# A change to a kernel

A Trainium2 kernel in raw Bass. Each change is traced through the code before it is run; then its result is given, and at the end why.

## The inputs

From the reference program:

~~~python
kernel_name = 'mk_decoder_postln_d1_seqx_r2_0c94f0'
~~~

The reference program's inputs, by name, type and shape:

~~~text
x: float32 [8, 1024, 512]
ctx_2048: float32 [8, 64, 1024]
mask_BxS2_if0: int32 [8, 64]
L0_attn_proj_mat: float32 [32, 128]
L0_attn_Wq: float32 [512, 512]
L0_attn_bq: float32 [512]
L0_attn_Wk: float32 [512, 512]
L0_attn_bk: float32 [512]
L0_attn_Wv: float32 [512, 512]
L0_attn_bv: float32 [512]
L0_attn_Wo: float32 [512, 512]
L0_attn_bo: float32 [512]
L0_xattn_W_in: float32 [512, 512]
L0_xattn_b_in: float32 [512]
L0_xattn_g_res: float32 [512]
L0_xattn_g_init: float32 [1024]
L0_ffn_weight: float32 [512, 512]
L0_ffn_bias: float32 [512]
~~~

## The kernel

This version passes the check below. Parts that the changes do not touch are left out, as marked.

~~~python
from contextlib import ExitStack
import numpy as np
import concourse.bass as bass
from concourse import mybir
from concourse.alu_op_type import AluOpType as ALU
F32 = mybir.dt.float32
F32R = mybir.dt.float32r
BF16 = mybir.dt.bfloat16
I32 = mybir.dt.int32
ACT = mybir.ActivationFunctionType
AX_X = mybir.AxisListType.X
P = 128
BATCH, SEQ, D = 8, 1024, 512
HEADS, DH, MAP = 16, 32, 128
PATCHES, DCTX = 64, 1024
KD = D // P
CHUNK = 512
TPC = CHUNK // P
CHUNKS = SEQ // CHUNK
HPG = P // DH
GROUPS = HEADS // HPG
UNIT = 1024
KPAIRS = CHUNKS * GROUPS
PAIRS_A = 2 * KPAIRS
START = 11
HALVES = 2
TPH = TPC // HALVES
ROW = D + 1
RMS_COL = D
LN_EPS = 1e-5
RMS_EPS = 1e-5
ROUND = 12582912.0
TWO_PI = float(np.nextafter(np.float32(2 * np.pi), np.float32(0)))
HALF_PI = float(np.float32(np.pi / 2))
TURNS = 1.0 / (2 * np.pi * np.sqrt(DH))
BLOCK = 32
FP6_MAX = 7.5
SCALE_MIN = 1e-30
NBLK = D // BLOCK
FP6_ROUND = 1.5 * 2.0 ** 20
EXPONENT = 0x7F800000
MAGNITUDE = 0x7FFFFFFF
NEVER = 2.0 ** 20
class Order:
    def __init__(self, steps, left, tail=None, first=None, added=()):
        self.full = {s: n for n, s in enumerate(steps)}
        self.first = {s: n for n, s in enumerate(s for s in first or steps if s not in left and s in self.full)}
        self.tail = {s: n for n, s in enumerate(s for s in tail or steps if (s in left and s in self.full) or s in added)}
        self.n, self.left, self.left_over = len(steps), len(self.tail) - len(added), left
    def place(self, mode, step, back=0):
        if back:
            return self.first[step] - self.n
        if mode == "first":
            return self.first[step]
        if mode == "tail":
            return self.tail[step] - self.left
        return self.full[step] - self.left
    def of(self, mode, step, by):
        return self.place(mode, step, back=by in self.left_over and step not in self.left_over)
    def at(self, i, mode, step, back=0):
        return i * self.n + self.place(mode, step, back)
    def ring(self, mode, step, depth):
        assert self.n % depth == 0
        return self.place(mode, step) % depth
def wait(eng, sem, value):
    if isinstance(value, int) and value <= 0:
        return
    eng.wait_ge(sem, value)
def attention_steps():
    K = lambda c, g: ("k", c, g)
    Q = lambda c, g: ("q", c, g)
    V = lambda c, t: ("v", c, t)
    W = lambda c, t: ("wo", c, t)
# ... lines 74 to 76 left out
    cos = lambda w: ("cos", w)
# ... lines 78 to 80 left out
    after = {
        11: [sin(11), Q(1, 1), cos(11), norm(1, 0), norm(1, 1), V(0, 0), out(10)],
        12: [sin(12), Q(1, 2), cos(12), V(0, 1), out(11)],
        13: [sin(13), Q(1, 3), cos(13), W(0, 0), W(0, 1), out(12)],
        14: [sin(14), K(0, 0), cos(14), W(0, 2), W(0, 3), stats(0), out(13)],
        15: [sin(15), K(0, 1), cos(15), V(0, 2), norm(0, 0), out(14), norm(0, 1)],
# ... lines 87 to 101 left out
    turn = steps.index(V(0, 0))
# ... lines 103 to 105 left out
    after = {
        0: [V(0, 0), sin(0), K(0, 2), ("halves", "q"), cos(0), V(0, 1)],
        1: [sin(1), K(0, 3), cos(1), V(0, 2), V(0, 3), V(1, 0), kv(0)],
        2: [sin(2), K(1, 0), cos(2), V(1, 1), kv(1)],
    }
# ... lines 111 to 114 left out
    after = {
        12: [sin(12), Q(1, 2), cos(12), out(11)],
        13: [sin(13), Q(1, 3), cos(13), W(0, 0), out(12)],
        14: [sin(14), cos(14), W(0, 1), W(0, 2), wf(0), out(13)],
        15: [sin(15), cos(15), W(0, 3), stats(0), wf(1), out(14), wf(2), out(15), wf(3), norm(0, 0), norm(0, 1), ("ends",), W(1, 0),
             ("repeats",), W(1, 1), W(1, 2), W(1, 3), stats(1), norm(1, 0), norm(1, 1)],
# ... lines 121 to 125 left out
def attention(nc, x, xT, WqT, bq, WkT, bk, WvT, bv, WoT, bo, proj, eye, lens, triangle, WinT, g_res, Wf,
# ... lines 127 to 129 left out
    GEMM = ("k", "q", "v", "wo", "kvt", "wf")
# ... lines 131 to 136 left out
    with ctx:
        sb = lambda name, shape, dt=F32: ctx.enter_context(nc.sbuf_tensor(name, shape, dt))
        ps = lambda name, shape: ctx.enter_context(nc.psum_tensor(name, shape, F32))
        sem = lambda name: ctx.enter_context(nc.semaphore(name))
# ... lines 141 to 148 left out
        half_power = sb("half_power", [P, 2, TPC])
        eps = sb("eps", [P, 2, TPC])
# ... lines 151 to 163 left out
        res = sb("res", [P, TPC, ROW])
        stats = sb("stats", [P, TPC, 6])
        moments = sb("moments", [P, TPC, 2])
        counted = sb("counted", [P, 1])
        ln = sb("ln", [P, 6, TPC])
# ... lines 169 to 171 left out
        bank = [ps(f"bank{r}", [P, D]) for r in range(2)]
        xt_loaded = sem("xt_loaded")
        x_loaded = [sem(f"x_loaded{h}") for h in range(HALVES)]
        stored = [sem("stored0"), kept.stored]
        split_hi, x_split = sem("split_hi"), sem("x_split")
        x_biased = sem("x_biased")
        out_done, out_free = sem("out_done"), sem("out_free")
        product_done, bank_free, hi_ready = sem("product_done"), sem("bank_free"), sem("hi_ready")
        phase_ready, rounded, frac_ready = sem("phase_ready"), sem("rounded"), sem("frac_ready")
        sin_done, fold_ready = sem("sin_done"), sem("fold_ready")
        feat_ready, feat_used = sem("feat_ready"), sem("feat_used")
        kv_saved = sem("kv_saved")
        summed, stats_done, moments_done = sem("summed"), sem("stats_done"), sem("moments_done")
        ln_step, normed_ready = sem("ln_step"), sem("normed_ready")
        in_rows = lambda a: a[:].rearrange("p a b -> p (a b)").rearrange("p (k o) -> p k o", k=KD)
        stage = {"v": in_rows(feat[3]), "k": in_rows(feat[1]), "q": in_rows(feat[2]), "o": res[:, :, 0:D]}
        scratch = sb("scratch", [P, 2, D])
        pstage = scratch[:, 0, 0:MAP]
        w_in = {m: sem(f"w{m}_in") for m in "vkqo"}
        bias_in, const_in, zeroed, proj_in, scaled = sem("bias_in"), sem("const_in"), sem("zeroed"), sem("proj_in"), sem("scaled")
        w_hi_done = {m: sem(f"w{m}_hi_done") for m in "vkqo"}
        x_part_in, k_part_in = [sem(f"x_part_in{n}") for n in range(KD)], [sem(f"k_part_in{n}") for n in range(KD)]
        x_part_hi, x_part_lo = sem("x_part_hi"), sem("x_part_lo")
        w_split = {m: sem(f"w{m}_split") for m in "vkqo"}
        proj_hi_done, proj_split = sem("proj_hi_done"), sem("proj_split")
# ... lines 197 to 213 left out
        per_block = lambda a, n: a[:, n, :].unsqueeze(2).to_broadcast([P, NBLK, BLOCK])
        PEAKS, ROUNDED, MOVED = 3, lambda n: 5 + 4 * n, lambda n: KD + 5 * n
        bias_loads = [(bv_all[:], bv.rearrange("(a n) -> a n", a=1).to_broadcast([P, D])), (bias["k"][:], bk), (bias["q"][:], bq)]
        const_loads = [(ident[:], eye), (bo_all[:], bo.rearrange("(a n) -> a n", a=1).to_broadcast([P, D])),
                       (g_res_col[:], g_res), (lens_i[:], lens), (triangle_sb[:], triangle), (kept.decay[:], decay)]
        const_loads += [(kept.patch_of_row[h * PATCHES:(h + 1) * PATCHES, :], places[1:PATCHES + 1].rearrange("(p a) -> p a", a=1))
                        for h in range(P // PATCHES)]
        BIASES, CONSTS = 16 * len(bias_loads), 16 * len(const_loads)
        xT_v = xT.rearrange("(k p) (c t) -> c p k t", p=P, t=CHUNK)
        x_v = x.rearrange("(c l p) d -> c p l d", p=P, l=TPC)
        normed_v = normed.rearrange("(c l p) d -> c p l d", p=P, l=TPC)
        LAST = BATCH
        LN_STEPS = 8
        in_half = lambda h: slice(h * TPH, h * TPH + TPH)
        first_uses = {mode: [next(s for s in order if s[0] in ("k", "v") and s[1] == c) for c in range(CHUNKS)]
                      for mode, order in (("first", first), ("loop", steps))}
        first_uses["tail"], first_uses["last"] = [], first_uses["loop"]
        def att_parts(c, g, mode):
            if mode == "tail" and c == 1:
                return xt_hi[0][:, g, :], xt_lo[0][:, g, :]
            return (spare_hi, spare_lo) if c == 1 and g == 0 else (att_hi[:, g, :], att_lo[:, g, :])
        def batch_of(i, step):
            return i - 1 if step in left else i
        def steps_of(mode):
            return {"tail": tail, "first": first, "loop": steps, "last": steps}[mode]
        block = ctx.enter_context(nc.Block())
        @block.sync
        def _(sp):
            def load_xt(k):
                sp.wait_ge(x_split, k)
                sp.dma_start(kept.xt_raw[:], xT_v[k]).then_inc(xt_loaded, 16)
            def load_x(k):
                if isinstance(k, int) and k == 0:
                    sp.wait_ge(w_split["o"], KD)
                for h in range(HALVES):
                    wait(sp, stored[h], 16 * k)
                    sp.dma_start(res[:, in_half(h), 0:D], x_v[k][:, in_half(h), :]).then_inc(x_loaded[h], 16)
            def store(k, last=False):
                for h in range(HALVES):
                    sp.wait_ge(normed_ready, HALVES * k + h + 1)
                    sp.dma_start(normed_v[k][:, in_half(h), :], res[:, in_half(h), :]).then_inc(kept.stored if last else stored[h], 16)
            def batch(i, mode):
                if mode == "first":
                    wk_v = WkT.rearrange("(k p) o -> p k o", p=P)
                    for n in range(KD):
                        sp.dma_start(kept.xt_raw[:, n, :], xT_v[0][:, n, :]).then_inc(x_part_in[n], 16)
                        sp.dma_start(stage["k"][:, n, :], wk_v[:, n, :]).then_inc(k_part_in[n], 16)
                    sp.wait_ge(zeroed, 1)
                    for r in range(HPG):
                        sp.dma_start(scratch[DH * r:DH * r + DH, 0, 0:MAP], proj).then_inc(proj_in, 16)
                    for m, w in (("v", WvT), ("q", WqT), ("o", WoT)):
# ... lines 265 to 307 left out
        def _(pool):
            def split(own, c, i, mode):
                k = 2 * own + c
                pool.wait_ge(xt_loaded, 16 * k)
                if not (isinstance(own, int) and own == 0):
                    pool.wait_ge(product_done, order.at(i, mode, ("q", c, GROUPS - 1)) + 1)
                for n in range(KD):
                    last = pool.tensor_tensor(xt_hi[c][:, n, :], kept.xt_raw[:, n, :], zero[:].to_broadcast([P, CHUNK]), ALU.add)
                last.then_inc(split_hi, 1)
                pool.wait_ge(split_hi, k)
                for n in range(KD):
                    last = pool.tensor_tensor(xt_lo[c][:, n, :], kept.xt_raw[:, n, :], xt_hi[c][:, n, :].bitcast(F32), ALU.subtract)
                last.then_inc(x_split, 1)
            def add_bias(k):
                if isinstance(k, int) and k == 0:
                    pool.wait_ge(const_in, CONSTS)
                for h in range(HALVES):
                    pool.wait_ge(x_loaded[h], 16 * (k + 1))
                    for t in range(h * TPH, h * TPH + TPH):
                        last = pool.tensor_tensor(res[:, t, 0:D], res[:, t, 0:D], bo_all[:], ALU.add)
                    last.then_inc(x_biased, 1)
            def powers(k, last=False):
                var = moments[:, :, 1]
                shifted, rstd, vr, square, inv, scale = (ln[:, n, :] for n in range(6))
                base = k * LN_STEPS
                def step(n, instruction):
                    instruction.then_inc(ln_step, 1)
                    pool.wait_ge(ln_step, base + n)
                pool.wait_ge(moments_done, k + 1)
                step(1, pool.tensor_tensor(shifted, var, eps[:, 0, :], ALU.add))
                step(2, pool.tensor_tensor(rstd, shifted, half_power[:, 0, :], ALU.pow))
                step(3, pool.tensor_tensor(vr, var, rstd, ALU.mult))
                step(4, pool.tensor_tensor(square, vr, rstd, ALU.mult))
                step(5, pool.tensor_tensor(shifted, square, eps[:, 1, :], ALU.add))
                step(6, pool.tensor_tensor(inv, shifted, half_power[:, 0, :], ALU.pow))
                step(7, pool.tensor_tensor(scale, rstd, inv, ALU.mult))
                if last:
                    for h in range(HALVES):
                        pool.wait_ge(stored[h], 16 * k)
                pool.tensor_tensor(res[:, :, RMS_COL:RMS_COL + 1].rearrange("p t o -> p (t o)"), shifted,
                                   half_power[:, 1, :], ALU.pow).then_inc(ln_step, 1)
            def add_last_bias():
                pool.wait_ge(x_last_in, 16)
                for h in range(HALVES):
                    for t in range(h * TPH, h * TPH + TPH):
                        last = pool.tensor_tensor(x_last[:, t, :], x_last[:, t, :], bo_all[:], ALU.add)
                    last.then_inc(x_biased, 1)
            def quantise_weight():
                pool.wait_ge(wf_step, PEAKS)
                for n in range(KD):
                    pool.tensor_tensor(row_blocks(wf_grid[:, n, :]), row_blocks(wf_grid[:, n, :]), per_block(winv, n), ALU.mult).then_inc(wf_moved, 1)
                for n in range(KD):
                    pool.wait_ge(wf_step, ROUNDED(n))
                    pool.wait_ge(wf_moved, MOVED(n))
                    pool.tensor_tensor(wq, wf_grid[:, n, :], wround, ALU.add).then_inc(wf_moved, 1)
                    pool.wait_ge(wf_moved, MOVED(n) + 1)
                    pool.tensor_tensor(wq, wq, wround, ALU.subtract).then_inc(wf_moved, 1)
                    pool.wait_ge(wf_moved, MOVED(n) + 2)
                    pool.tensor_tensor(wf_grid[:, n, :], wq, wf_grid[:, n, :], ALU.subtract).then_inc(wf_moved, 1)
                    pool.wait_ge(wf_step, ROUNDED(n) + 2)
                    pool.tensor_tensor(wq, wq, wf_grid[:, n, :], ALU.subtract).then_inc(wf_moved, 1)
                    pool.wait_ge(wf_moved, MOVED(n) + 4)
                    pool.tensor_tensor(row_blocks(wf_grid[:, n, :]), row_blocks(wq), per_block(wscale, n), ALU.mult).then_inc(wf_moved, 1)
                pool.wait_ge(wf_moved, MOVED(KD))
            def residual_weight(i):
                pool.wait_ge(win_in, 16)
                pool.wait_ge(product_done, order.at(i, "last", ("k", CHUNKS - 1, GROUPS - 1)) + 1)
                for n in range(KD):
                    pool.tensor_tensor(win_stage[:, n, :], win_stage[:, n, :], g_res_col[:, n:n + 1].to_broadcast([P, D]), ALU.mult).then_inc(win_scaled, 1)
                for n in range(KD):
                    pool.wait_ge(win_scaled, n + 1)
                    pool.tensor_tensor(whi["k"][:, n, :], win_stage[:, n, :], zero[:].to_broadcast([P, D]), ALU.add).then_inc(win_hi_done, 1)
                for n in range(KD):
                    pool.wait_ge(win_hi_done, n + 1)
                    pool.tensor_tensor(wlo["k"][:, n, :], win_stage[:, n, :], whi["k"][:, n, :].bitcast(F32), ALU.subtract).then_inc(win_split, 1)
            def batch(i, mode):
                if mode == "first":
                    split(0, 1, 0, mode)
                    split(1, 0, 0, mode)
                    add_bias(0)
                    return
                if mode == "tail":
                    add_last_bias()
                    residual_weight(i - 1)
                    powers(2 * i - 2)
                    powers(2 * i - 1, last=True)
                    return
                split(i, 1, i, mode)
                powers(2 * i - 2)
                add_bias(2 * i - 1)
                if mode != "last":
                    split(i + 1, 0, i, mode)
                else:
                    quantise_weight()
                powers(2 * i - 1)
                add_bias(2 * i)
            pool.wait_ge(zeroed, 1)
            batch(0, "first")
            with pool.Fori(1, LAST - 1) as i:
                batch(i, "loop")
            batch(LAST - 1, "last")
            batch(LAST, "tail")
        @block.tensor
        def _(pe):
            def product(out, left_hi, left_lo, right_hi, right_lo, in_parts=False):
                for n in range(KD):
                    if in_parts:
                        pe.wait_ge(x_split if n == KD - 1 else x_part_lo, 1 if n == KD - 1 else n + 1)
                        pe.wait_ge(w_split["k"], n + 1)
                    pe.matmul(out, left_hi(n), right_hi(n), start=(n == 0), stop=False)
                    pe.matmul(out, left_hi(n), right_lo(n), start=False, stop=False)
                    last = pe.matmul(out, left_lo(n), right_hi(n), start=False, stop=(n == KD - 1))
                return last
            def key_phases(hi, lo):
                for t in range(TPC):
                    tok = slice(t * P, t * P + P)
                    for n, (st, pr) in enumerate(((hi, proj_hi), (lo, proj_hi), (hi, proj_lo))):
                        for h in range(HPG):
                            rows = slice(DH * h, DH * h + DH)
                            last = pe.matmul(phases[:, h, tok], st[rows, tok], pr[rows, :], start=(n == 0), stop=(n == 2))
                return last
            def query_phases(hi, lo):
                for n, (st, pr) in enumerate(((hi, proj_hi), (lo, proj_hi), (hi, proj_lo))):
                    for h in range(HPG):
                        rows = slice(DH * h, DH * h + DH)
                        last = pe.matmul(phases[:, h, :], pr[rows, :], st[rows, :], start=(n == 0), stop=(n == 2))
                return last
            def batch(i, mode):
                def freed(*places):
                    wait(pe, bank_free, i * order.n + max(places) + 1)
                for s in steps_of(mode):
                    kind, own = s[0], batch_of(i, s)
# ... lines 440 to 465 left out
                    elif kind == "phase":
                        w = s[1]
                        freed(order.of(mode, gemm_of(w), s))
                        wait(pe, frac_ready, 2 * (PAIRS_A * own + w))
                        fill = key_phases if w < KPAIRS else query_phases
                        fill(stack_hi[w % 2], stack_lo[w % 2]).then_inc(phase_ready, 1)
                    elif kind == "kv":
                        w = s[1]
                        c, g = w // GROUPS, w % GROUPS
                        if w == 0:
                            wait(pe, kv_saved, 2 * i)
                            if mode != "first":
                                pe.wait_ge(out_free, out_order.at(i, mode, ("out", PAIRS_A - 1)) + 1)
# ... lines 479 to 498 left out
                    elif kind == "out":
# ... lines 500 to 502 left out
                        if w < KPAIRS + len(out_part):
                            freed(order.place(mode, ("kvt", w - KPAIRS)))
                            pe.wait_ge(kv_saved, 2 * own + w - KPAIRS + 1)
                        wait(pe, out_free, out_order.at(i, mode, s) - len(out_part) + 1)
                        b = out_part[w % len(out_part)]
                        for half in range(2):
# ... lines 509 to 540 left out
        def _(act):
            def batch(i, mode):
                for s in steps_of(mode):
# ... lines 544 to 566 left out
                    elif kind == "sin":
                        w, own = s[1], batch_of(i, s)
                        for p in range(2):
                            f = feat[2 * (w % 2) + p]
                            act.wait_ge(frac_ready, 2 * (PAIRS_A * own + w) + p + 1)
                            act.activation(f[:, 1, :], f[:, 0, :], ACT.Sin, scale=-TWO_PI).then_inc(sin_done, 1)
                    elif kind == "cos":
                        w, own = s[1], batch_of(i, s)
                        for p in range(2):
                            f = feat[2 * (w % 2) + p]
                            act.wait_ge(fold_ready, 2 * (PAIRS_A * own + w) + p + 1)
                            act.activation(f[:, 0, :], f[:, 0, :], ACT.Sin, scale=-TWO_PI, bias=HALF_PI).then_inc(feat_ready, 1)
                    elif kind in ("k", "q"):
                        _, c, g = s
                        b = bank[order.ring(mode, s, 2)]
                        w = (0 if kind == "k" else KPAIRS) + c * GROUPS + g
                        act.wait_ge(product_done, order.at(i, mode, s) + 1)
                        wait(act, phase_ready, PAIRS_A * batch_of(i, s) + w - 1)
                        act.activation(stack_hi[w % 2][:], b[:], ACT.Identity, bias=bias[kind][:, g:g + 1]).then_inc(hi_ready, 1)
                    elif kind == "out":
# ... lines 587 to 608 left out
        def _(dve):
            def low_parts(m):
                for n in range(KD):
                    if m == "k":
                        dve.wait_ge(x_part_hi, n + 1)
                        last = dve.tensor_tensor(xt_lo[0][:, n, :], kept.xt_raw[:, n, :], xt_hi[0][:, n, :].bitcast(F32), ALU.subtract)
                        last.then_inc(x_split if n == KD - 1 else x_part_lo, 1)
                    dve.wait_ge(w_hi_done[m], n + 1)
                    dve.tensor_tensor(wlo[m][:, n, :], stage[m][:, n, :], whi[m][:, n, :].bitcast(F32), ALU.subtract).then_inc(w_split[m], 1)
            def weight_peaks():
                dve.wait_ge(wf_in, 16)
                dve.tensor_reduce(wscale[:], in_blocks(wf_grid), AX_X, ALU.max, apply_absolute_value=True).then_inc(wf_step, 1)
                dve.wait_ge(wf_step, 1)
                dve.tensor_scalar(wscale[:], wscale[:], 1.0 / FP6_MAX, SCALE_MIN, ALU.mult, ALU.max).then_inc(wf_step, 1)
                dve.wait_ge(wf_step, 2)
                dve.reciprocal(winv[:], wscale[:]).then_inc(wf_step, 1)
            def weight_steps(n):
                dve.wait_ge(wf_moved, n + 1)
                dve.wait_ge(wf_step, ROUNDED(n) - 2)
                dve.tensor_scalar(wround.bitcast(I32), wf_grid[:, n, :].bitcast(I32), EXPONENT, None, ALU.bitwise_and).then_inc(wf_step, 1)
                dve.wait_ge(wf_step, ROUNDED(n) - 1)
                dve.tensor_scalar(wround, wround, 1.0, FP6_ROUND, ALU.max, ALU.mult).then_inc(wf_step, 1)
            def weight_ties(n):
                dve.wait_ge(wf_moved, MOVED(n) + 3)
                dve.scalar_tensor_tensor(wf_grid[:, n, :], wround, 2.0 ** -4 / FP6_ROUND, wf_grid[:, n, :], ALU.mult, ALU.is_equal).then_inc(wf_step, 1)
                dve.wait_ge(wf_step, ROUNDED(n) + 1)
                dve.scalar_tensor_tensor(wf_grid[:, n, :], wround, 2.0 ** -3 / FP6_ROUND, wf_grid[:, n, :], ALU.mult, ALU.mult).then_inc(wf_step, 1)
            def batch(i, mode):
                for s in steps_of(mode):
                    if mode == "first" and s == ("phase", 3):
                        dve.wait_ge(w_in["o"], 16)
                        dve.tensor_copy(whi["o"][:], stage["o"]).then_inc(w_hi_done["o"], 1)
                        dve.wait_ge(w_hi_done["o"], 1)
                        dve.tensor_tensor(wlo["o"][:], stage["o"], whi["o"][:].bitcast(F32), ALU.subtract).then_inc(w_split["o"], KD)
                    if s[0] == "halves":
                        low_parts(s[1])
                    if mode == "last" and s == ("cos", 3):
                        weight_peaks()
                    elif mode == "last" and s == ("cos", 4):
                        weight_steps(0)
                    elif mode == "last" and s[0] == "cos" and 5 <= s[1] <= 8:
                        weight_ties(s[1] - 5)
                        if s[1] < 8:
                            weight_steps(s[1] - 4)
                    kind, own = s[0], batch_of(i, s)
                    if kind in GEMM:
                        n = order.at(i, mode, s)
                        b = bank[order.ring(mode, s, 2)]
                    if kind == "phase":
                        w = s[1]
                        for p in range(2):
                            f = feat[2 * (w % 2) + p]
                            dve.wait_ge(rounded, 2 * (PAIRS_A * own + w) + p + 1)
                            dve.scalar_tensor_tensor(f[:, 0, :], f[:, 0, :], ROUND, phases[:, 2 * p:2 * p + 2, :].rearrange("p h n -> p (h n)"),
                                                     ALU.subtract, ALU.subtract).then_inc(frac_ready, 1)
                    elif kind == "sin":
# ... lines 665 to 670 left out
                    elif kind in ("k", "q"):
# ... lines 672 to 674 left out
                        dve.scalar_tensor_tensor(stack_lo[w % 2][:], b[:], bias[kind][:, g:g + 1], stack_hi[w % 2][:].bitcast(F32),
                                                 ALU.add, ALU.subtract).then_inc(bank_free, 1)
                    elif kind == "v":
                        _, c, t = s
                        dve.wait_ge(product_done, n + 1)
                        if mode != "first":
                            dve.wait_ge(feat_used, KPAIRS * (i - 1) + GROUPS * c + GROUPS)
                        dve.tensor_tensor(v[c][:, t, :], b[:], bv_all[:], ALU.add).then_inc(bank_free, 1)
                    elif kind == "kvsave":
                        pair = slice(2 * s[1], 2 * s[1] + 2)
                        dve.wait_ge(feat_used, KPAIRS * i + GROUPS + 2 + 2 * s[1])
                        dve.tensor_scalar(kv_rows[:, pair, :], kv_sum[:, pair, :], 1.0 / MAP, None, ALU.mult).then_inc(kv_saved, 1)
                    elif kind == "kvt":
                        dve.wait_ge(product_done, n + 1)
# ... lines 689 to 696 left out
                    elif kind == "wo":
# ... lines 698 to 701 left out
                        row = x_last[:, t, :] if mode == "tail" and c == CHUNKS - 1 else res[:, t, 0:D]
                        last = dve.tensor_tensor(row, b[:], row, ALU.add)
                        last.then_inc(bank_free, 1)
                        dve.wait_ge(bank_free, n + 1)
                        dve.bn_stats(stats[:, t, :], row).then_inc(stats_done, 1)
                    elif kind == "stats":
                        k = 2 * own + s[1]
                        dve.wait_ge(stats_done, TPC * (k + 1))
                        dve.tensor_scalar(counted[:], stats[:, 0, 0:1], 1.0, None, ALU.mult)
                        for t in range(TPC):
                            last = dve.bn_aggr(moments[:, t, :], stats[:, t, :])
                        last.then_inc(moments_done, 1)
                    elif kind == "norm":
                        k = 2 * own + s[1]
                        dve.wait_ge(ln_step, LN_STEPS * (k + 1))
                        closing = mode == "tail" and s[1] == CHUNKS - 1
                        if closing:
                            dve.wait_ge(stored[s[2]], 16 * k)
                        for t in range(s[2] * TPH, s[2] * TPH + TPH):
                            last = dve.tensor_scalar(res[:, t, 0:D], x_last[:, t, :] if closing else res[:, t, 0:D], moments[:, t, 0:1], ln[:, 5, t:t + 1],
                                                     ALU.subtract, ALU.mult)
                        last.then_inc(normed_ready, 1)
                    elif kind == "wf":
                        m = s[1]
                        dve.wait_ge(wf_hi_done, m + 1)
                        dve.tensor_tensor(wlo["v"][:, m, :], b[:], whi["v"][:, m, :].bitcast(F32), ALU.subtract).then_inc(bank_free, 1)
                    elif kind == "ends":
                        dve.wait_ge(ends_summed, 1)
                        dve.wait_ge(wf_moved, MOVED(KD))
                        dve.tensor_scalar(ends[:], kv_sum[0:PATCHES, 0, 0:BATCH], -1.0, None, ALU.add).then_inc(ends_step, 1)
                        dve.wait_ge(ends_step, 1)
                        dve.tensor_scalar(wrapped[:], ends[:], 0.0, float(SEQ), ALU.is_lt, ALU.mult).then_inc(ends_step, 1)
                        dve.wait_ge(ends_step, 2)
                        dve.tensor_tensor(ends[:], ends[:], wrapped[:], ALU.add).then_inc(ends_step, 1)
                        dve.wait_ge(ends_step, 3)
                        dve.tensor_copy(all_ones[:], ones_row[:].to_broadcast([PATCHES, PATCHES])).then_inc(ends_step, 1)
                        dve.tensor_tensor(spread, ident[0:PATCHES, 0:PATCHES].unsqueeze(1).to_broadcast([PATCHES, BATCH, PATCHES]),
                                          ends[:].unsqueeze(2).to_broadcast([PATCHES, BATCH, PATCHES]), ALU.mult).then_inc(ends_step, 1)
                    elif kind == "repeats":
                        dve.wait_ge(ends_spread, 1)
# ... lines 742 to 744 left out
                        dve.tensor_tensor(equal, equal, triangle_sb[:].unsqueeze(1).to_broadcast([PATCHES, BATCH, PATCHES]),
                                          ALU.subtract).then_inc(ends_step, 1)
                        dve.wait_ge(ends_step, 7)
                        dve.tensor_reduce(repeats[:], equal, AX_X, ALU.max).then_inc(ends_step, 1)
                        dve.tensor_scalar(wrapped[:], ends[:], 0.0, None, ALU.is_lt).then_inc(ends_step, 1)
                        dve.wait_ge(ends_step, 9)
                        dve.tensor_tensor(repeats[:], repeats[:], wrapped[:], ALU.max).then_inc(ends_step, 1)
                        dve.wait_ge(ends_step, 10)
                        dve.scalar_tensor_tensor(ends[:], repeats[:], NEVER, ends[:], ALU.mult, ALU.max)
            dve.memset(half_power[:, 0, :], -0.5)
            dve.memset(half_power[:, 1, :], 0.5)
            dve.memset(eps[:, 0, :], LN_EPS)
            dve.memset(eps[:, 1, :], RMS_EPS)
            dve.memset(zero[:], 0.0)
            dve.memset(ones_row[:], 1.0).then_inc(zeroed, 1)
            low_parts("k")
            dve.wait_ge(proj_in, 16 * HPG)
            dve.tensor_scalar(pstage, pstage, TURNS, None, ALU.mult).then_inc(scaled, 1)
            dve.wait_ge(scaled, 1)
            dve.tensor_copy(proj_hi[:], pstage).then_inc(proj_hi_done, 1)
            dve.wait_ge(proj_hi_done, 1)
            dve.tensor_tensor(proj_lo[:], pstage, proj_hi[:].bitcast(F32), ALU.subtract).then_inc(proj_split, 1)
            dve.wait_ge(const_in, CONSTS)
            dve.tensor_copy(lens_f[:], lens_i[:]).then_inc(lens_ready, 1)
            dve.wait_ge(bias_in, BIASES)
# ... lines 770 to 774 left out
PAIR = 2
TILES = range(PAIR)
PAIRS = BATCH * SEQ // (PAIR * P)
PPB = SEQ // (PAIR * P)
BODY_BATCHES = 2
BODY = BODY_BATCHES * PPB
BODIES = PAIRS // BODY
LIN, SCALE, QUANT, BACK, FFN = 1, 2, 3, 3, 4
RING = BODY
def slot_order(mode, s):
# ... lines 785 to 793 left out
            [("quant",), ("lin", 0), ("lin", 1), ("scale",), ("turn", 0), ("ffn", 0), ("ffn", 1), ("turn", 1),
             ("means",), ("back", 0), ("back", 1), ("norms",)],
        )[s]
    if mode == "tail":
        return (
            [("quant",), ("scale",), ("lin", 0), ("lin", 1), ("ffn", 0), ("ffn", 1), ("means",), ("back", 0),
             ("back", 1), ("norms",)],
            [("quant",), ("scale",), ("ffn", 0), ("ffn", 1), ("norms",), ("means",), ("back", 0), ("back", 1)],
            [("quant",), ("ffn", 0), ("ffn", 1), ("means",), ("back", 0), ("back", 1), ("norms",)],
            [("ffn", 0), ("ffn", 1), ("norms",), ("means",)],
        )[s]
    if s % PPB == PPB - 2:
        return [("quant",), ("lin", 0), ("lin", 1), ("scale",), ("turn", 0), ("ffn", 0), ("select",), ("turn", 1), ("ffn", 1),
                ("means",), ("back", 0), ("back", 1), ("norms",)]
    if s % PPB == PPB - 1:
        return [("quant",), ("lin", 0), ("patch",), ("lin", 1), ("count",), ("scale",), ("turn", 0), ("ffn", 0), ("choose",),
                ("turn", 1), ("table",), ("ffn", 1), ("means",), ("back", 0), ("back", 1), ("norms",)]
    return [("quant",), ("lin", 0), ("lin", 1), ("scale",), ("turn", 0), ("ffn", 0), ("turn", 1), ("ffn", 1), ("means",),
            ("back", 0), ("back", 1), ("norms",)]
OF_BATCH = ("select", "count", "choose", "patch", "table")
def slot_steps(mode, s):
    lag = {"lin": LIN, "scale": SCALE, "quant": QUANT, "back": BACK, "ffn": FFN}
    batch_pair = 0 if mode == "first" and s == 0 else PPB * (s // PPB + 1)
    of = lambda what: batch_pair if what in OF_BATCH else s - lag.get(what, 0)
    steps = [(what, of(what), *tile) for what, *tile in slot_order(mode, s)]
    return [x for x in steps if mode != "last" or x[0] not in OF_BATCH or x[1] < BODY]
def context_and_quantised(nc, normed, ctx_in, bf, kept, out):
    slots = {mode: [slot_steps(mode, s) for s in range(FFN if mode == "tail" else BODY)] for mode in ("first", "loop", "last", "tail")}
    GEMM = ("lin", "turn", "ffn", "back")
    every = {mode: [x for slot in slots[mode] for x in slot] for mode in slots}
    left = {x for x in every["loop"] if x[1] < 0}
    def order_of(*kinds):
        return Order([x for x in every["loop"] if x[0] in kinds], left, every["tail"], every["first"])
    GEMM = ("lin", "turn", "ffn", "back")
# ... lines 828 to 830 left out
    with ctx:
        sb = lambda name, shape, dt=F32: ctx.enter_context(nc.sbuf_tensor(name, shape, dt))
        ps = lambda name, shape: ctx.enter_context(nc.psum_tensor(name, shape, F32))
        sem = lambda name: ctx.enter_context(nc.semaphore(name))
# ... lines 835 to 843 left out
        var = sb("var", [P, 2 * PAIR])
# ... lines 845 to 858 left out
        scale = [sb(f"scale{r}", [P, PAIR * NBLK]) for r in range(2)]
        inv = sb("inv", [P, PAIR * NBLK])
# ... lines 861 to 863 left out
        shifted = sb("shifted", [P, 2 * PAIR])
        rstd = sb("rstd", [P, 2 * PAIR])
# ... lines 866 to 871 left out
        patch = sb("patch", [PATCHES, D])
        table = sb("table", [P, D])
# ... lines 874 to 882 left out
        biased, means_ready, var_ready, shifted_ready = sem("biased2"), sem("means_ready"), sem("var_ready"), sem("shifted_ready")
# ... lines 884 to 886 left out
        def runs(mode, step):
            return step[1] < 0 if mode == "tail" else (mode in ("loop", "last") or step[1] >= 0)
        def place(mode, step):
            if step in order.full:
                return order.place(mode, step)
            return order.place(mode, (step[0], step[1] + BODY, *step[2:]), back=1)
        def slots_of(mode):
            return enumerate(slots[mode])
        def norms_of(mode, s):
            return [(lag, first) for what, lag, first in (("lin", LIN, 0), ("ffn", FFN, PAIR)) if runs(mode, (what, s - lag))]
        STATS = {
# ... lines 898 to 904 left out
        def _(sp):
            def body(i, mode):
                for s, _ in slots_of(mode):
                    if mode != "first":
                        sp.wait_ge(stored[s % RING], 16 * i)
                    if mode != "first" or s >= len(kept.first_rows):
                        sp.dma_start(xs[s % RING], normed_v[BODY * i + s]).then_inc(x_loaded[s % RING], 16)
                    if s in CONTEXT_LOADS[mode]:
                        b = BODY_BATCHES * i + s // PPB + 1
                        sp.wait_ge(patch_ready, b)
                        sp.dma_start(context, ctx_in[b]).then_inc(context_in, 16)
            CONTEXT_LOADS = {"first": (3, 5), "loop": (1, 5), "last": (1,)}
# ... lines 917 to 922 left out
        def _(pool):
            wide = lambda a: a[:].unsqueeze(2).to_broadcast([P, PAIR * NBLK, BLOCK])
            blocks = lambda a: a[:].rearrange("p (b j) -> p b j", j=BLOCK)
            def body(i, mode):
                for s, steps in slots_of(mode):
                    for step in steps:
                        kind, k = step[0], step[1]
                        pair = BODY * i + k
                        if kind == "select" and mode != "tail":
                            pool.wait_ge(mean_square_ready, BODY_BATCHES * i + k // PPB + 1)
                            pool.tensor_tensor(shifted_square[:], mean_square[:], rms_eps[:], ALU.add).then_inc(square_shifted, 1)
                            pool.wait_ge(square_shifted, BODY_BATCHES * i + k // PPB + 1)
                            pool.tensor_tensor(ctx_inv[:], shifted_square[:], minus_half[0:PATCHES, 0:1], ALU.pow).then_inc(ctx_inv_ready, 1)
                        elif kind == "scale" and runs(mode, step):
                            pool.wait_ge(scale_ready, pair + 1)
                            if mode != "first" or k >= 2:
                                pool.wait_ge(product_done, i * order.n + place(mode, ("back", k - 2, PAIR - 1)) + 1)
                            for t in TILES:
                                rows = scaled[k % 2][:, t * D:(t + 1) * D].rearrange("p (b j) -> p b j", j=BLOCK)
# ... lines 942 to 945 left out
                        elif kind == "norms":
                            slot = BODY * i + s
                            pool.wait_ge(means_ready, 2 * (slot + 1))
                            wait(pool, var_ready, STATS[mode](i, s))
                            pool.tensor_tensor(shifted[:], var[:], eps4[:], ALU.add).then_inc(shifted_ready, 1)
                            pool.wait_ge(shifted_ready, slot + 1)
                            pool.tensor_tensor(rstd[:], shifted[:], minus_half[:], ALU.pow).then_inc(rstd_ready, 1)
                            pool.wait_ge(rstd_ready, slot + 1)
                            pool.tensor_tensor(shift[:], neg_mean[:], rstd[:], ALU.mult).then_inc(shift_ready, 1)
                        elif kind == "quant" and runs(mode, step):
                            pool.wait_ge(rounded, pair + 1)
# ... lines 957 to 959 left out
                            pool.wait_ge(q_ready, pair + 1)
                            pool.tensor_tensor(blocks(scaled[k % 2]), blocks(quantised), wide(scale[k % 2]), ALU.mult).then_inc(d_ready, 1)
                            for t in TILES:
                                last = pool.tensor_tensor(xs[k % RING][:, t, 0:D], xs[k % RING][:, t, 0:D], bf_all[:], ALU.add)
# ... lines 964 to 971 left out
        def _(pe):
            def product(o, hi, lo, w_hi, w_lo, closed):
                for n in range(KD):
                    cols = slice(n * P, n * P + P)
                    pe.matmul(o, hi[:, cols], w_hi[:, n, :], start=(n == 0), stop=False)
                    pe.matmul(o, hi[:, cols], w_lo[:, n, :], start=False, stop=False)
                    last = pe.matmul(o, lo[:, cols], w_hi[:, n, :], start=False, stop=(closed and n == KD - 1))
                return last
            def body(i, mode):
                def freed(*places):
                    wait(pe, bank_free, i * order.n + max(places) + 1)
                for step in (x for _, steps in slots_of(mode) for x in steps if runs(mode, x)):
                    kind, k = step[0], step[1]
# ... lines 985 to 1004 left out
                    elif kind == "count":
                        pe.wait_ge(at_end_ready, batch + 1)
                        wait(pe, chosen_ready, batch)
                        for h in range(SEQ // D):
                            last = pe.matmul(counts[:, h * D:(h + 1) * D], ones[:], at_end[:, h * D:(h + 1) * D], start=True, stop=True)
                        last.then_inc(counted, 1)
                    elif kind == "table":
                        pe.wait_ge(patch_ready, batch + 1)
                        wait(pe, table_read, batch)
                        pe.matmul(table_sum[:], decay[:], patch[:], start=True, stop=True).then_inc(table_done, 1)
                    elif kind == "back":
                        pe.wait_ge(d_ready, BODY * i + k + 1)
# ... lines 1017 to 1030 left out
        def _(act):
            def store(i, k):
                pair = BODY * i + k
                act.wait_ge(normed3, PAIR * (pair + 1))
                act.dma_start(out_v[pair], xs[k % RING][:, :, 0:D]).then_inc(stored[k % RING], 16)
            def body(i, mode):
                for s, steps in slots_of(mode):
                    if mode != "first" or s > FFN:
                        store(i, s - FFN - 1)
                    for step in steps:
# ... lines 1041 to 1046 left out
                        elif kind == "select" and mode != "tail":
                            act.wait_ge(context_in, 16 * (BODY_BATCHES * i + k // PPB + 1))
                            act.activation(squares[:], context, ACT.Square, scale=DCTX ** -0.5, accum_out=mean_square[:]).then_inc(mean_square_ready, 1)
                        elif kind == "table" and mode != "tail":
                            batch = BODY_BATCHES * i + k // PPB
                            act.wait_ge(table_read, batch + 1)
                            act.activation(table_parts[(k // PPB) % BODY_BATCHES][:], table[:], ACT.Identity).then_inc(table_hi, 1)
                        elif kind == "norms":
                            act.wait_ge(means_ready, 2 * (BODY * i + s + 1))
                            for lag, first in norms_of(mode, s):
                                for n in range(first, first + PAIR):
                                    act.activation(centred[n][:], xs[(s - lag) % RING][:, n - first, 0:D], ACT.Square, scale=D ** -0.5,
                                                   bias=neg_part[:, n:n + 1], accum_out=var[:, n:n + 1]).then_inc(var_ready, 1)
                    act.wait_ge(shift_ready, BODY * i + s + 1)
                    for kind, lag, ready, first in (("lin", LIN, normed2, 0), ("ffn", FFN, normed3, PAIR)):
                        if not runs(mode, (kind, s - lag)):
                            continue
                        for t in TILES:
                            n = first + t
                            rows = xs[(s - lag) % RING][:, t, 0:D]
                            act.activation(rows, rows, ACT.Identity, scale=rstd[:, n:n + 1], bias=shift[:, n:n + 1]).then_inc(ready, 1)
            act.dma_start(bf_all[:], bf.rearrange("(a n) -> a n", a=1).to_broadcast([P, D])).then_inc(bias_in, 16)
            body(0, "first")
# ... lines 1070 to 1077 left out
        def _(dve):
            def body(i, mode):
                for s, steps in slots_of(mode):
                    slot = BODY * i + s
                    for step in steps:
# ... lines 1083 to 1093 left out
                        elif kind == "lin":
                            rows = xs[k % RING]
                            dve.wait_ge(product_done, n + 1)
                            dve.scalar_tensor_tensor(rows[:, t, 0:D], rows[:, t, 0:D], rows[:, t, RMS_COL:RMS_COL + 1], b[:],
                                                     ALU.mult, ALU.add, accum_out=sums[s % 2][:, t:t + 1]).then_inc(bank_free, 1)
                        elif kind in ("turn", "back"):
                            hi, lo = (turn_hi, turn_lo) if kind == "turn" else (back_hi, back_lo)
                            dve.wait_ge(hi_ready, hi_order.at(i, mode, step) + 1)
                            dve.tensor_tensor(lo[t][:], b[:], hi[t][:].bitcast(F32), ALU.subtract).then_inc(bank_free, 1)
                        elif kind == "patch":
                            dve.wait_ge(ctx_inv_ready, batch + 1)
                            dve.scalar_tensor_tensor(patch[:], context[:, 0:D], ctx_inv[:], g_init_all, ALU.mult, ALU.mult).then_inc(patch_ready, 1)
                        elif kind == "choose":
                            dve.wait_ge(counted, batch + 1)
# ... lines 1108 to 1164 left out
    back = np.arange(PATCHES)[None, :] - np.arange(PATCHES)[:, None]
# ... lines 1166 to 1176 left out
class Kept:
    def __init__(self, nc, ctx):
        sb = lambda name, shape, dt=F32: ctx.enter_context(nc.sbuf_tensor(name, shape, dt))
# ... lines 1180 to 1186 left out
        self.x_loaded = [ctx.enter_context(nc.semaphore(f"x2_loaded{r}")) for r in range(RING)]
        self.context_in = ctx.enter_context(nc.semaphore("context_in"))
        self.decay = sb("decay_sb", [PATCHES, P])
        self.patch_of_row = sb("patch_of_row", [P, 1])
        self.stored = ctx.enter_context(nc.semaphore("stored"))
# ... lines 1192 to 1194 left out
def program(nc, t, out):
    normed = nc.dram_tensor("normed", (BATCH * SEQ, ROW), F32, kind="Internal").ap()
    with ExitStack() as ctx:
        kept = Kept(nc, ctx)
        attention(nc, t["x"], t["xT"], t["WqT"], t["bq"], t["WkT"], t["bk"], t["WvT"], t["bv"], t["WoT"], t["bo"],
                  t["proj"], t["eye"], t["lens"], t["triangle"], t["WinT"], t["g_res"], t["Wf"],
                  t["b_in"], t["g_init"], t["decay"], t["places"], t["ctx"], kept, normed)
        context_and_quantised(nc, normed, t["ctx"], t["bf"], kept, out)
def kernel(**inputs):
    import concourse.bacc as bacc
    from concourse.bass_utils import run_bass_kernel_spmd
    nc = bacc.Bacc("TRN2", target_bir_lowering=False, num_devices=1)
    arrays = _layout(inputs)
    tensors = {n: nc.dram_tensor(n, a.shape, mybir.dt.from_np(a.dtype), kind="ExternalInput").ap() for n, a in arrays.items()}
    out = nc.dram_tensor("out", (BATCH, SEQ, D), F32, kind="ExternalOutput").ap()
    program(nc, tensors, out)
    return run_bass_kernel_spmd(nc, [arrays], core_ids=[0]).results[0]["out"]
~~~

## The check

Each version is built for the chip and then run in the instruction-level simulator with its race detector on. The run must end, and the outputs must be finite and agree with the reference within bounds. A version can fail by a data race, a semaphore race, a deadlock, NaN or inf, wrong values, a read of memory that it has not written, or a refusal by the build. The simulator fills memory that was never written with NaN and refuses most reads of bytes that still belong to an earlier tile. The race detector takes semaphore waits and drains, with what follows from them, as order. Queue order serves between TensorE's matmuls and transposes, except in the row-tile case below; on another engine it does not order a compute instruction's write after an earlier compute instruction's read, whatever the distance. It also counts as data races, when nothing orders them, two engines on one PSUM bank and 32-partition quadrant, reads included; two matmuls from different row tiles of one tiling mode into one bank and quadrant; and two Pool instructions in which different Q7 cores both read or both write the same 16 partitions, the cores being counted from each operand's start partition. A wait on an engine's compute instruction covers its earlier compute instructions. Most reads of SBUF or PSUM bytes last written under another tensor's name are refused, padding included.

## Change 1, to the kernel above

~~~diff
--- before.py
+++ after.py
@@ -181,7 +181,7 @@
         sin_done, fold_ready = sem("sin_done"), sem("fold_ready")
         feat_ready, feat_used = sem("feat_ready"), sem("feat_used")
         kv_saved = sem("kv_saved")
-        summed, stats_done, moments_done = sem("summed"), sem("stats_done"), sem("moments_done")
+        stats_done, moments_done, var_ready = sem("stats_done"), sem("moments_done"), sem("var_ready")
         ln_step, normed_ready = sem("ln_step"), sem("normed_ready")
         in_rows = lambda a: a[:].rearrange("p a b -> p (a b)").rearrange("p (k o) -> p k o", k=KD)
         stage = {"v": in_rows(feat[3]), "k": in_rows(feat[1]), "q": in_rows(feat[2]), "o": res[:, :, 0:D]}
@@ -223,7 +223,7 @@
         x_v = x.rearrange("(c l p) d -> c p l d", p=P, l=TPC)
         normed_v = normed.rearrange("(c l p) d -> c p l d", p=P, l=TPC)
         LAST = BATCH
-        LN_STEPS = 8
+        LN_STEPS = 5
         in_half = lambda h: slice(h * TPH, h * TPH + TPH)
         first_uses = {mode: [next(s for s in order if s[0] in ("k", "v") and s[1] == c) for c in range(CHUNKS)]
                       for mode, order in (("first", first), ("loop", steps))}
@@ -249,6 +249,7 @@
                     wait(sp, stored[h], 16 * k)
                     sp.dma_start(res[:, in_half(h), 0:D], x_v[k][:, in_half(h), :]).then_inc(x_loaded[h], 16)
             def store(k, last=False):
+                sp.wait_ge(ln_step, LN_STEPS * (k + 1))
                 for h in range(HALVES):
                     sp.wait_ge(normed_ready, HALVES * k + h + 1)
                     sp.dma_start(normed_v[k][:, in_half(h), :], res[:, in_half(h), :]).then_inc(kept.stored if last else stored[h], 16)
@@ -328,24 +329,19 @@
                     last.then_inc(x_biased, 1)
             def powers(k, last=False):
                 var = moments[:, :, 1]
-                shifted, rstd, vr, square, inv, scale = (ln[:, n, :] for n in range(6))
+                spread_var, scale, shifted, rstd, root = (ln[:, n, :] for n in (0, 5, 1, 2, 3))
                 base = k * LN_STEPS
-                def step(n, instruction):
-                    instruction.then_inc(ln_step, 1)
-                    pool.wait_ge(ln_step, base + n)
-                pool.wait_ge(moments_done, k + 1)
-                step(1, pool.tensor_tensor(shifted, var, eps[:, 0, :], ALU.add))
-                step(2, pool.tensor_tensor(rstd, shifted, half_power[:, 0, :], ALU.pow))
-                step(3, pool.tensor_tensor(vr, var, rstd, ALU.mult))
-                step(4, pool.tensor_tensor(square, vr, rstd, ALU.mult))
-                step(5, pool.tensor_tensor(shifted, square, eps[:, 1, :], ALU.add))
-                step(6, pool.tensor_tensor(inv, shifted, half_power[:, 0, :], ALU.pow))
-                step(7, pool.tensor_tensor(scale, rstd, inv, ALU.mult))
+                pool.wait_ge(var_ready, k + 1)
+                pool.tensor_tensor(scale, spread_var, half_power[:, 0, :], ALU.pow).then_inc(ln_step, 1)
+                pool.tensor_tensor(shifted, var, eps[:, 0, :], ALU.add).then_inc(ln_step, 1)
+                pool.tensor_tensor(root, spread_var, half_power[:, 1, :], ALU.pow).then_inc(ln_step, 1)
+                pool.wait_ge(ln_step, base + 3)
+                pool.tensor_tensor(rstd, shifted, half_power[:, 0, :], ALU.pow).then_inc(ln_step, 1)
+                pool.wait_ge(ln_step, base + 4)
                 if last:
                     for h in range(HALVES):
                         pool.wait_ge(stored[h], 16 * k)
-                pool.tensor_tensor(res[:, :, RMS_COL:RMS_COL + 1].rearrange("p t o -> p (t o)"), shifted,
-                                   half_power[:, 1, :], ALU.pow).then_inc(ln_step, 1)
+                pool.tensor_tensor(res[:, :, RMS_COL:RMS_COL + 1].rearrange("p t o -> p (t o)"), root, rstd, ALU.mult).then_inc(ln_step, 1)
             def add_last_bias():
                 pool.wait_ge(x_last_in, 16)
                 for h in range(HALVES):
@@ -388,7 +384,6 @@
                     return
                 if mode == "tail":
                     add_last_bias()
-                    residual_weight(i - 1)
                     powers(2 * i - 2)
                     powers(2 * i - 1, last=True)
                     return
@@ -399,6 +394,7 @@
                     split(i + 1, 0, i, mode)
                 else:
                     quantise_weight()
+                    residual_weight(i)
                 powers(2 * i - 1)
                 add_bias(2 * i)
             pool.wait_ge(zeroed, 1)
@@ -642,14 +638,14 @@
                         dve.tensor_tensor(wlo["o"][:], stage["o"], whi["o"][:].bitcast(F32), ALU.subtract).then_inc(w_split["o"], KD)
                     if s[0] == "halves":
                         low_parts(s[1])
-                    if mode == "last" and s == ("cos", 3):
+                    if mode == "last" and s == ("cos", 2):
                         weight_peaks()
-                    elif mode == "last" and s == ("cos", 4):
+                    elif mode == "last" and s == ("cos", 3):
                         weight_steps(0)
-                    elif mode == "last" and s[0] == "cos" and 5 <= s[1] <= 8:
-                        weight_ties(s[1] - 5)
-                        if s[1] < 8:
-                            weight_steps(s[1] - 4)
+                    elif mode == "last" and s[0] == "cos" and 4 <= s[1] <= 7:
+                        weight_ties(s[1] - 4)
+                        if s[1] < 7:
+                            weight_steps(s[1] - 3)
                     kind, own = s[0], batch_of(i, s)
                     if kind in GEMM:
                         n = order.at(i, mode, s)
@@ -711,9 +707,12 @@
                         for t in range(TPC):
                             last = dve.bn_aggr(moments[:, t, :], stats[:, t, :])
                         last.then_inc(moments_done, 1)
+                        wait(dve, ln_step, LN_STEPS * k)
+                        dve.wait_ge(moments_done, k + 1)
+                        dve.tensor_scalar(ln[:, 0, :], moments[:, :, 1], 1.0 + RMS_EPS, LN_EPS * RMS_EPS, ALU.mult, ALU.add).then_inc(var_ready, 1)
                     elif kind == "norm":
                         k = 2 * own + s[1]
-                        dve.wait_ge(ln_step, LN_STEPS * (k + 1))
+                        dve.wait_ge(ln_step, LN_STEPS * k + 1)
                         closing = mode == "tail" and s[1] == CHUNKS - 1
                         if closing:
                             dve.wait_ge(stored[s[2]], 16 * k)
@@ -754,7 +753,6 @@
             dve.memset(half_power[:, 0, :], -0.5)
             dve.memset(half_power[:, 1, :], 0.5)
             dve.memset(eps[:, 0, :], LN_EPS)
-            dve.memset(eps[:, 1, :], RMS_EPS)
             dve.memset(zero[:], 0.0)
             dve.memset(ones_row[:], 1.0).then_inc(zeroed, 1)
             low_parts("k")
~~~

### Trace

1. The diff, in order.
 - Semaphores: `summed` is dropped and `var_ready` is added.
 - `LN_STEPS` goes from 8 to 5.
 - SP `store(k)` first waits for `ln_step` at 5(k+1).
 - Pool `powers`: `ln` rows 0, 5, 1, 2, 3; waits on `var_ready`; five increments of `ln_step`; the last instruction writes `RMS_COL`.
 - `residual_weight` moves from tail to last, after `quantise_weight` and before `powers(13)`.
 - DVE weight steps (`wf_step`, `wf_moved`) move one `cos` earlier.
 - DVE `stats` gains two waits and a `tensor_scalar` from `moments` into `ln[:, 0, :]`.
 - DVE `norm` waits for `LN_STEPS * k + 1`, no longer for the whole of `powers(k)`.
 - The memset of `eps[:, 1, :]` goes.

2. `summed`: no printed line uses the old name in this function. Uses in omitted lines cannot be seen, and none is assumed.

3. Arithmetic. The old scale is rstd·inv with rstd = (v+e)^-½ and inv = (v/(v+e)+e)^-½. The product is (v + e(v+e))^-½ = (v(1+e)+e²)^-½. The new operand is `1.0 + RMS_EPS, LN_EPS * RMS_EPS` by mult then add, which matches. The old `RMS_COL` is (v/(v+e)+e)^½ = sqrt(spread)·rstd, and the new one is `root` times `rstd`. The values agree. e² = 1e-10 is a normal fp32 number, and spread is positive, so no NaN comes from `pow`.

4. Operand legality and first writers. `ln`, `moments`, `half_power` are SBUF with shape [P, TPC]; the DVE `tensor_scalar` reads `moments` with stride 2, an ordinary free-dim step. `ln[:, 0, :]` is written by DVE before `var_ready`, and Pool waits `var_ready` at k+1. `half_power` is covered by `zeroed`. `eps[:, 1, :]` has no printed reader left.

5. `ln_step` counts. For k=0: scale 1, shifted 2, root 3, rstd 4, RMS 5. For k=14: 71 to 75; for k=15: 76 to 80. Can the wait at 5k+1 be met by a different increment, with three Pool instructions issued back to back? The check says that a wait on an engine's compute instruction covers its earlier compute instructions, so these increments are taken in queue order. The first increment is scale's. The kernel's `win_scaled` with waits at n+1 works on the same basis, and all increments are from one engine. No semaphore race is found here.

6. Hazards inside `powers`. `rstd` needs `shifted`: the wait at base+3 covers it. The RMS product needs `rstd` and `root`: base+4 covers both. Does the next trip's `root` overwrite row 3 before the last RMS read ends? Pool waits `var_ready` at k+2, and DVE increments that only after `wait(dve, ln_step, LN_STEPS * k)` with the next k, that is 5(k+1). That closes row 3 and rows 1 and 2, and the same DVE wait stands ahead of the DVE rewrite of row 0. Row 5 is read by `norm(k)` on DVE before the next `var_ready`, whose wait covers it.

7. `store(k)`: `RMS_COL` is now possibly written after `normed_ready`, so the added wait at 5(k+1) is needed and present. `norm` writes columns 0:D while Pool writes column D, disjoint bytes.

8. `residual_weight(7)` in last waits for `order.at(7, "last", ("k", 1, 3)) + 1`, the same number as before (`i - 1` with i = 8). K(1,3) comes before `norm(1, 0)`, which stands after pair 11, and does not depend on `powers(13)`. Where `win_in` is issued lies in omitted SP lines, so a cycle through it cannot be judged. `whi["k"]` is last read by K(1,3) in that batch, which the wait covers.

9. Weight steps: `weight_peaks` at cos 2, `weight_steps(0)` at cos 3, ties 0 to 3 at cos 4 to 7. Pool reaches `quantise_weight` after `powers(12)` and `add_bias(13)`. `powers(12)` needs `stats(0)` of own 6, which stands at pair 15, ahead of cos 2 in the rotated order. No cycle shows.

10. `moments` as a shared buffer. Writers: DVE `bn_aggr`. Pool reader: `shifted` = `var` + eps, increment 5k+2. Formerly `norm` waited for all of `powers(k)` before the next `stats` could write. Now `norm` waits for 5k+1 only, and the new `wait(dve, ln_step, LN_STEPS * k)` stands after the `bn_aggr` loop. What orders `bn_aggr` of k+1 after `shifted` of k?

11. Middle trip, k=4 to 5. `wo` for chunk 5 adds into `res`, which needs x loaded for chunk 5. That load waits `stored` of chunk 4, and `store(4)` waits `ln_step` 25. Pool's `add_bias(5)` also follows `powers(4)` in its queue. The bias must be in `res` before `wo`'s row is complete; the `wo` wait itself is in omitted lines, presumably on `x_biased`. With it, `bn_stats` and then `bn_aggr` follow `shifted`. This trip is covered.

12. Tail, k=14 to 15. Pool runs `add_last_bias()`, then `powers(14)`, then `powers(15, last=True)`. The row of W(1, t) is `x_last[:, t, :] if mode == "tail" and c == CHUNKS - 1`, biased by `add_last_bias`, which is before `powers(14)`. So that `x_biased` wait does not cover `shifted` of 14, and no reload of `res` stands in the chain.

13. DVE in the tail, from `stats(0)` to `stats(1)`: `stats(0)`, wf(1) to wf(3) with out(14) and out(15) between them, `norm(0, 0)`, `norm(0, 1)`, `ends`, W(1,0), `repeats`, W(1,1) to W(1,3), `stats(1)`. `norm(0, *)` waits `ln_step` at 71, scale only; `shifted` is 72. `ends` waits `wf_moved` at MOVED(KD), incremented by Pool in batch last, and `ends_summed`. `repeats` waits `ends_spread` and `ends_step`. W(1, t) needs `product_done`; the weight splits that PE can depend on come from `residual_weight` or `quantise_weight`, all before `powers(14)`. `stats(1)` waits `stats_done` at 64, DVE's own, and then `bn_aggr` writes `moments`. The wait at 75 comes only afterwards, and `stored` is awaited only in the closing `norm`.

14. So `bn_aggr` of chunk 15 writes `moments[:, t, :]`, column 1 included, with nothing ordering it after Pool's read in `shifted` of chunk 14. In time the Pool op would finish long before, so values stay right, but the detector takes only waits and drains as order. The overview page of the Trainium skill says that engines run in parallel and synchronize only through semaphores.

15. Weighing. The unordered write-after-read on `moments` in the tail is present on every schedule by the printed lines. The omitted `win_in` issue is the only other place with a possible failure, and it is unproven. Values, counts and `ln` rows hold. The forecast is a data race between DVE's `bn_aggr` for the last chunk and Pool's `shifted` for the chunk before it.

Verdict before the run: it fails with a data race (chance of passing: 13 in 100).

### Result

The version failed with a data race.

~~~text
RaceCondition: Single-core race (core 0)
WRITE(moments) without proper synchronization with prior op READ(moments) which is Pool instruction #297, but this WRITE is only synchronized with Pool instructions through #296.
Prior Instruction I-463 :  PL TensorTensor out=[dt.float32@ln_set+4:[[24, 128], [1, 4]]] in=[dt.float32@moments_set+1:[[8, 128], [2, 4]], dt.float32@eps_set:[[8, 128], [1, 4]]] op=AluOpType.add  update:S[ln_step]++1
Current Instruction I-5047 : DVE BNStatsAggregate out=[dt.float32@moments_set:[[8, 128], [1, 2]]] in=[dt.float32@stats_set:[[24, 128], [1, 6]]] 
~~~

## Trying a fix

Step 14 found this: DVE `BNStatsAggregate` I-5047 writes `moments`, which Pool's `shifted` I-463, #297, reads; `norm`'s wait at `LN_STEPS * k + 1` reaches only `scale`, #296. The existing `LN_STEPS * k` wait must precede `bn_aggr`; there it also still guards `ln` row 0.

~~~diff
--- before.py
+++ after.py
@@ -705,8 +705,8 @@
                         dve.wait_ge(stats_done, TPC * (k + 1))
                         dve.tensor_scalar(counted[:], stats[:, 0, 0:1], 1.0, None, ALU.mult)
+                        wait(dve, ln_step, LN_STEPS * k)
                         for t in range(TPC):
                             last = dve.bn_aggr(moments[:, t, :], stats[:, t, :])
                         last.then_inc(moments_done, 1)
-                        wait(dve, ln_step, LN_STEPS * k)
                         dve.wait_ge(moments_done, k + 1)
                         dve.tensor_scalar(ln[:, 0, :], moments[:, :, 1], 1.0 + RMS_EPS, LN_EPS * RMS_EPS, ALU.mult, ALU.add).then_inc(var_ready, 1)
~~~

For chunk 15 the wait at 75 now precedes `bn_aggr`, so all of `powers(14)`, its read of `moments` included, is finished. Counts are unchanged. `powers(14)` needs only `var_ready` at 15, raised by the previous `stats`, so no cycle arises. `norm` keeps its early start. The moved `residual_weight` ran before the reported tail instructions; what remains open includes the rest of `stats(1)`, `powers(15, last=True)`, the closing `norm`, the last store and the second function. Chance of passing: 88 in 100.

The patched version passed the check.

The pass confirms that the moved wait closes the race on `moments`, with no fault behind it; the patched version was not run on a chip. It cures the fault and gives up the overlap of `bn_aggr` with the rest of the previous `powers`. "must precede" is too strong: a separate wait for `shifted`, 72, would do. "needs only `var_ready`" is false: `add_last_bias` and its `x_last_in` wait come first in Pool's queue.

## Why change 1 failed

The deciding rule is the check's: between DVE and Pool only semaphore waits and drains, with what follows from them, give order. In the passing kernel `norm` waited for `LN_STEPS * (k + 1)`, all of `powers(k)`, before the next `stats`.

On a chip the hazard is real by the Trainium skill's architecture page, which calls unsynced concurrent access to the same memory a hazard. Whether these two would ever meet in time was not run, so harm is unclear.

The trace in hindsight. Step 9 is false in one detail: the loop order, which the last batch runs (`steps`), prints `stats(0)` after pair 14; it likely stands after pair 15 in the tail's list. Its conclusion, that `stats(0)` comes ahead of cos 2, does not change. Step 4's shape [P, TPC] is that of the slices used; `ln`, `moments` and `half_power` are declared with three dimensions. Step 13 is false in one detail: not all weight splits come from `residual_weight` or `quantise_weight`, since DVE itself writes `wlo["o"]` in the first batch and `wlo["v"]` in its `wf` steps. No printed split needs `powers(14)`, so its conclusion does not change. Steps 12 to 14 decided it, and their counts hold. The message confirms that no omitted line gave DVE order over that read, which step 13 could not show. Step 11's `x_biased` cover rests on a left-out line ("presumably"), and the order of K(1,3) in step 8 and of `stats(0)` ahead of cos 2 in step 9 rests partly on left-out lines. The pass of the patched version, which keeps the moved `residual_weight` and the earlier weight steps, shows no cycle through `win_in` or through step 9's order. "In time the Pool op would finish long before" in step 14 is not run.

To carry over. When a consumer's wait is weakened to an earlier increment of a counter, list every buffer that the later instructions on that counter still read or write, and find what now orders the next conflicting access to each, trip by trip, the tail included.
